# Head 1 value preparation split into tile halves and spread over mask steps, with new signal counts for the value and packing semaphores

A Trainium2 kernel in raw Bass, reviewed for correctness before it was run.

## The reference

~~~python
import numpy as np
import jax
import jax.numpy as jnp
def _softmax(x, axis=-1):
    return jax.nn.softmax(x, axis=axis)
def _gelu(x):
    return jax.nn.gelu(x, approximate=True)
def _silu(x):
    return jax.nn.silu(x)
def _sigmoid(x):
    return jax.nn.sigmoid(x)
def _layernorm(x, axis=-1, eps=1e-5):
    m = jnp.mean(x, axis=axis, keepdims=True)
    v = jnp.var(x, axis=axis, keepdims=True)
    return (x - m) / jnp.sqrt(v + eps)
def _scatter_add(tgt, idx, src, axis=0):
    return tgt.at[idx].add(src)
def _segment_sum(src, seg, n):
    return jax.ops.segment_sum(src, seg, n)
kernel_name = 'mk_adj_resnorm_d2_adj_512_10e2f9'
def setup_inputs(seed: int = 0):
    np.random.seed(seed)
    _w = jnp.asarray
    def _rec_inputs():
        import jax
        import jax.numpy as jnp
        _gk = jax.random.key(seed)
        x = -0.0005207 + 1.001 * jax.random.normal(jax.random.fold_in(_gk, 1), (16, 1024, 512), jnp.float32)
        _w = (1.0 + jnp.arange(1024, dtype=jnp.float32)) ** -0.5
        _w = _w / _w.mean()
        _pij = jnp.clip(0.015625 * _w[:, None] * _w[None, :], 0.0, 1.0)
        _a = jax.random.uniform(jax.random.fold_in(_gk, 2), (16, 1024, 1024)) < _pij
        _a = jnp.logical_or(_a, jnp.eye(1024, dtype=bool))
        _af = _a.astype(jnp.float32)
        adj = _af
        return x, adj
    x, adj = _rec_inputs()
    def _L0_gnn_setup():
        import jax, jax.numpy as jnp
        import numpy as np
        N = 4096
        F_IN = 512
        UNITS = 64
        HEADS = 8
        NEG_BIG = -10000000000.0
        key = jax.random.key(seed)
        ks = jax.random.split(key, 7)
        X = jax.random.normal(ks[0], (1, N, F_IN), dtype=jnp.float32)
        A = (jax.random.uniform(ks[1], (1, N, N)) < 0.008).astype(jnp.float32)
        A = jnp.maximum(A, jnp.eye(N, dtype=jnp.float32)[None])
        glorot = lambda k, shp: jax.random.uniform(k, shp, jnp.float32, -1.0, 1.0) * jnp.sqrt(6.0 / (shp[-2] + shp[-1]))
        W = glorot(ks[2], (HEADS, F_IN, UNITS))
        b = jnp.zeros((HEADS, UNITS), dtype=jnp.float32)
        a_self = glorot(ks[3], (HEADS, UNITS, 1))[..., 0]
        a_neigh = glorot(ks[4], (HEADS, UNITS, 1))[..., 0]
        return {'X': X, 'A': A, 'W': W, 'b': b, 'a_self': a_self, 'a_neigh': a_neigh}
    _L0_gnn_all = _L0_gnn_setup()
    _L0_gnn_in = {k: v for k, v in _L0_gnn_all.items() if k in ('W', 'b', 'a_self', 'a_neigh', )}
    del _L0_gnn_all
    def _L1_gnn_setup():
        import jax, jax.numpy as jnp
        import numpy as np
        EPS = 1e-06
        key = jax.random.key(seed)
        k1, k2, k3 = jax.random.split(key, 3)
        B, N, F, O = (8, 4096, 512, 512)
        x = jax.random.normal(k1, (B, N, F), dtype=jnp.float32)
        adj = jax.random.uniform(k2, (B, N, N), dtype=jnp.float32)
        W = jax.random.normal(k3, (O, 2 * F), dtype=jnp.float32) * (1.0 / np.sqrt(2 * F))
        return {'x': x, 'adj': adj, 'W': W}
    _L1_gnn_all = _L1_gnn_setup()
    _L1_gnn_in = {k: v for k, v in _L1_gnn_all.items() if k in ('W', )}
    del _L1_gnn_all
    return {
        "x": x,
        "adj": adj,
        "L0_gnn_W": _L0_gnn_in["W"],
        "L0_gnn_b": _L0_gnn_in["b"],
        "L0_gnn_a_self": _L0_gnn_in["a_self"],
        "L0_gnn_a_neigh": _L0_gnn_in["a_neigh"],
        "L1_gnn_W": _L1_gnn_in["W"],
    }
def reference(x, adj, L0_gnn_W, L0_gnn_b, L0_gnn_a_self, L0_gnn_a_neigh, L1_gnn_W):
    import jax
    import jax.numpy as jnp
    def _L0_gnn_ref(X, A, W, b, a_self, a_neigh):
        import jax, jax.numpy as jnp
        import numpy as np
        N = 4096
        F_IN = 512
        UNITS = 64
        HEADS = 8
        NEG_BIG = -10000000000.0
        feats = jnp.einsum('bnf,hfu->bhnu', X, W)
        e_self = jnp.einsum('bhnu,hu->bhn', feats, a_self)
        e_neigh = jnp.einsum('bhnu,hu->bhn', feats, a_neigh)
        dense = e_self[..., :, None] + e_neigh[..., None, :]
        dense = jax.nn.leaky_relu(dense, negative_slope=0.2)
        dense = dense + NEG_BIG * (1.0 - A[:, None, :, :])
        att = jax.nn.softmax(dense, axis=-1)
        out = jnp.einsum('bhij,bhju->bhiu', att, feats) + b[None, :, None, :]
        out = out.transpose(0, 2, 1, 3).reshape(X.shape[0], X.shape[1], HEADS * UNITS)
        return jax.nn.relu(out)
    def _L1_gnn_ref(x, adj, W):
        import jax, jax.numpy as jnp
        import numpy as np
        EPS = 1e-06
        deg = jnp.sum(adj, axis=-1, keepdims=True)
        agg = jnp.einsum('bij,bjf->bif', adj, x) / jnp.maximum(deg, EPS)
        cat = jnp.concatenate([x, agg], axis=2)
        out = jnp.einsum('bnf,of->bno', cat, W)
        return jax.nn.relu(out)
    x = _layernorm(x + _L0_gnn_ref(x, adj, L0_gnn_W, L0_gnn_b, L0_gnn_a_self, L0_gnn_a_neigh), axis=-1)
    x = _layernorm(x + _L1_gnn_ref(x, adj, L1_gnn_W), axis=-1)
    return x
_drawn_inputs = setup_inputs
def setup_inputs(seed=0):
    import zlib
    import numpy as np
    out = dict(_drawn_inputs(seed))
    spreads = {'L0_gnn_b': (0.0, 0.1)}
    factors = {}
    for name, (base, spread) in spreads.items():
        noise = np.random.default_rng([zlib.crc32(name.encode()), seed]).standard_normal(out[name].shape)
        drawn = base * np.exp(spread * noise) if base else spread * noise
        out[name] = jnp.asarray(drawn.astype(out[name].dtype))
    for name, factor in factors.items():
        out[name] = (out[name] * factor).astype(out[name].dtype)
    return out
~~~

## The kernel before

This version passed the check below.

Parts that the change does not touch are left out, as marked.

~~~python
from contextlib import ExitStack
import concourse.bass as bass
from concourse import mybir
F32 = mybir.dt.float32
F32R = mybir.dt.float32r
BF16 = mybir.dt.bfloat16
F16 = mybir.dt.float16
F8 = mybir.dt.float8e4
U16 = mybir.dt.uint16
ALU = mybir.AluOpType
ACT = mybir.ActivationFunctionType
AX = mybir.AxisListType
P = 128
LN_EPS = 1e-5
DEG_EPS = 1e-6
SLOPE = 0.2
STEP = 2.0 ** 100
X1_SCALE = 2.0 ** 11
MASK_SLOTS = 8
STEP_SLOTS = 4
PARTS = 3
EDGE = 0x00C0
UPPER_UNIT = 2.0 ** -9
LOWER_UNIT = -2.0
class Signal:
    def __init__(self, sem, per_batch):
        self.sem, self.per_batch = sem, per_batch
    def at(self, batch, count):
        assert 0 < count <= self.per_batch
        return batch * self.per_batch + count
def gat_sage_kernel(nc, x, adj, gat_w, gat_b, gat_self, gat_neigh, sage_w, out):
    B, N, D = x.shape
    H, _, U = gat_w.shape
    T = N // P
    KC = D // P
    HALF = T // 2
    U1 = U + 1
    HU = H * U
    SC = 2 * H
    BANK = 512
    TPB = BANK // P
    QPB = 3
    GROUPS = (T + QPB - 1) // QPB
    AGG_BANKS = ((0, 1, 2, 6), (7, 3, 0, 1))
    O1_BANKS = (4, 6)
    EARLY = 4
    WORD_SLOTS = 3
    PACKED_FROM = 1
    X1_SLOTS = 4
    SC_BANKS = (6, 5)
    WORDS_AT = {0: (0,), 1: (1,), 2: (2,), 4: (3, 4), 5: (5,), 6: (6,)}
    W1_BANKS = (2, 3)
    XT_BANKS = (6, 7, 6, 7, 0, 1, 0, 1)
    FT_BANKS = (0, 1, 4, 5, 4, 6, 4, 5)
    MAX_BANK = 3
    TURN_AT = (10, 13, 18, 21)
    FIRST, SECOND = slice(0, HALF), slice(HALF, T)
    VALUES_AT = {(h - 1) * T + (4 if h > 1 else 6): h for h in range(1, H)}
    CHAIN = 4 + 4 * T
    with ExitStack() as ctx:
        def sb(name, shape, dt):
            return ctx.enter_context(nc.sbuf_tensor(name, shape, dt))
        def sem(name):
            return ctx.enter_context(nc.semaphore(name))
        ident = sb("ident", [P, P], F32)
        ones16 = sb("ones16", [SC, P], F32)
        bias_bc = sb("bias_bc", [P, HU], F32)
        w0h = sb("w0h", [P, KC, HU], F32R)
        w0l = sb("w0l", [P, KC, HU], F32R)
        wah_wide = sb("wah_wide", [P, (KC - 1) * SC + P], F32R)
        wal_wide = sb("wal_wide", [P, (KC - 1) * SC + P], F32R)
        wah, wal = (w[:, 0:KC * SC].rearrange("p (c n) -> p c n", c=KC) for w in (wah_wide, wal_wide))
        w1h = sb("w1h", [P, 2 * KC, D], F32R)
        w1l = sb("w1l", [P, 2 * KC, D], F32R)
        xs = sb("xs", [P, T, D], F32)
        x1_parts = sb("x1_parts", [P, T, 2, D], F16)
        x1h, x1l = x1_parts[:, :, 0], x1_parts[:, :, 1]
        pool32 = x1_parts[:, :, :, :].rearrange("p t k d -> p (t k d)").bitcast(F32)
        ROW = 72
        HEAD = 2 * T * ROW
        HALF_HEAD = T * U1
        def head_of(words):
            return words.rearrange("p (k t u) -> p k t u", k=2, t=T)[:, :, :, 0:U1]
        val32 = [head_of(pool32[:, 0:HEAD]), head_of(pool32[:, T * D - HEAD:T * D])]
        lower = pool32[:, HEAD:HEAD + HALF_HEAD].rearrange("p (t u) -> p t u", u=U1)
        feat = sb("feat", [P, T, H, U1], F32)
        trh = sb("trh", [P, KC, HALF * P], F32R)
        trl = sb("trl", [P, KC, HALF * P], F32R)
# ... lines 89 to 91 left out
        ROW_BF = U1 + 1
        rows_bf = sb("rows_bf", [P, PARTS, 4 * T * ROW_BF], BF16)
        packed = rows_bf[:, :, :].rearrange(
            "p r (s k t u) -> p r s k t u", s=2, k=2, t=T)[:, :, :, :, :, 0:U1]
        adj_word = rows_bf[:, :, :].rearrange("p r n -> p (r n)")[:, 0:WORD_SLOTS * N].bitcast(U16).rearrange(
            "p (s n) -> p s n", s=WORD_SLOTS)
# ... lines 98 to 104 left out
        x1t_l = sb("x1t_l", [P, KC, P], F32R)
        step = sb("step", [P, STEP_SLOTS, N], U16)
        tail_x = step[:, :, :].rearrange("p s n -> p (s n)").bitcast(F32).rearrange("p (t d) -> p t d", t=HALF)
        mask = sb("mask", [P, MASK_SLOTS, N], U16)
        rest_words = [sb(f"rest32_{i}", [P, HEAD], F32) for i in range(2)]
        rest32 = [head_of(words[:]) for words in rest_words]
        def x1_turned_at(t):
            halves = rest_words[t // 2 % 2][:, :].bitcast(U16)
            return halves[:, t % 2 * 2 * D:(t % 2 + 1) * 2 * D].rearrange("p (k n) -> p k n", n=P)
        def x1_turned_part(t, part):
            return x1_turned_at(t)[:, part * KC:(part + 1) * KC, :].bitcast(F16)
        def upper_half(words):
            return words.bitcast(BF16).rearrange("p k t (u z) -> p k t u z", z=2)[:, :, :, :, 1]
        val = [(upper_half(val32[i]), upper_half(rest32[i]), packed[:, 2, i]) for i in range(2)]
        sc_nat = sb("sc_nat", [P, T, SC], F32)
        nmax16 = sb("nmax16", [SC, 2], F32)
# ... lines 121 to 152 left out
        a_bc = z
        wa32 = key_w[:, 0].rearrange("p t h -> p (t h)").rearrange("p (c n) -> p c n", c=KC)
        sage_raw = xs[:, :, :].rearrange("p t d -> p (t d)").rearrange("p (c f) -> p c f", c=KC)
        six = ctx.enter_context(nc.psum_tensor("six", [P, 6 * BANK], F32))
        bank = [six[:, k * BANK:(k + 1) * BANK] for k in range(6)]
        pair = ctx.enter_context(nc.psum_tensor("pair", [P, 2 * BANK], F32))
# ... lines 159 to 179 left out
        sc_ps = signal("sc_ps", 2)
        sc_f32 = signal("sc_f32", 2)
        nat_ps = signal("nat_ps", 1)
        nat_sb = signal("nat_sb", 1)
        first_max = signal("first_max", 1)
        first_diag = signal("first_diag", 1)
        diag_ok = signal("diag_ok", 1)
        max_ps = signal("max_ps", 1)
        weights_in = signal("weights_in", 3)
        weights = signal("weights", 3)
        qry_ok = signal("qry_ok", 1)
        ones_ok = signal("ones_ok", 1)
        chain = signal("chain", CHAIN)
        s_stored = signal("s_stored", 2 * 16)
        s_in = [signal(f"s_in{i}", 16 * H // 2) for i in range(2)]
        stepped = signal("stepped", H * T)
        masked = signal("masked", H * T)
        mask_used = signal("mask_used", H * (T - 1))
        val_f32 = signal("val_f32", H + 1)
        val_rest = signal("val_rest", H + 1)
        val_p2 = signal("val_p2", H + 1)
        val_packed = signal("val_packed", 2 * (H - PACKED_FROM))
        sums_ps = signal("sums_ps", H * GROUPS)
        lower_ok = signal("lower_ok", H * GROUPS)
        head_ok = signal("head_ok", H * GROUPS)
        deg_row = signal("deg_row", T)
        deg_max = signal("deg_max", 1)
        rdeg_ok = signal("rdeg_ok", 1)
        rden_ok = signal("rden_ok", 2)
        ln0_norm = signal("ln0_norm", T)
        ln0_sum = signal("ln0_sum", T)
        ln0_mv = signal("ln0_mv", T)
        ln0_sd = signal("ln0_sd", T)
        ln0_nb = signal("ln0_nb", T)
        x1_ok = signal("x1_ok", T)
        x1_hi = signal("x1_hi", T)
        x1_lo = signal("x1_lo", T)
        agg_ps = signal("agg_ps", 2 * KC)
        aggt_hi = signal("aggt_hi", 2 * KC)
        aggt_lo = signal("aggt_lo", 2 * KC)
# ... lines 220 to 232 left out
        y_ok = signal("y_ok", T)
        def rows(v):
            return v.rearrange("h u -> (h u)").partition_broadcast(P)
        s_dram = nc.dram_tensor("self_scores", [H, N], F32, kind="Internal").ap()
        def col(c):
            return slice(c * P, (c + 1) * P)
        N_CONST = 6
        block = ctx.enter_context(nc.Block())
        @block.sync
        def _(sp):
# ... lines 243 to 248 left out
            for t in range(1, HALF):
                load_lead(0, t)
            sp.dma_start(a_bc[:, 0, :], rows(gat_self)).then_inc(w_in[1], 16)
            sp.dma_start(a_bc[:, 1, :], rows(gat_neigh)).then_inc(w_in[1], 16)
            sp.dma_start(bias_bc[:, :], rows(gat_b)).then_inc(w_in[2], 16)
            sp.sem_inc(y_stored[0], 16)
            sp.sem_inc(y_stored[1], 16)
# ... lines 256 to 306 left out
            for b in range(B - 1):
# ... lines 308 to 323 left out
                for t in range(HALF, T):
                    load_tail(b + 1, t)
                sp.wait_ge(sums_ps.sem, sums_ps.at(b, H * GROUPS))
                for t in (2, 3):
                    load_adj(b + 1, t)
# ... lines 329 to 358 left out
        def _(pool):
# ... lines 360 to 369 left out
            for b in range(B):
                def norm(t):
                    if t >= 2:
                        pool.wait_ge(ln0_sum.sem, ln0_sum.at(b, t - 1))
                    pool.tensor_tensor(z[:, t % 2].rearrange("p (h u) -> p h u", h=H), feat[:, t, :, 0:U],
                                       rden[:, t, :].unsqueeze(2).broadcast_to([P, H, U]),
                                       ALU.mult).then_inc(ln0_norm.sem, 1)
                def x1_low(t):
                    pool.wait_ge(x1_ok.sem, x1_ok.at(b, t + 1))
                    pool.tensor_tensor(x1l[:, t, :], xs[:, t, :], x1h[:, t, :], ALU.subtract).then_inc(x1_lo.sem, 1)
                pool.wait_ge(rden_ok.sem, rden_ok.at(b, 1))
                pool.wait_ge(ln0_norm.sem, ln0_norm.at(b, 1))
# ... lines 382 to 390 left out
        def _(act):
            def copy(o, i, scale=1.0):
                return act.activation(o, i, ACT.Copy, scale=scale)
            def w1_high(c):
                act.wait_ge(w1_ps, c + 1)
                copy(w1h[:, c, :], bank[W1_BANKS[c % 2]][:]).then_inc(w1_hi, 1)
            def x_high(b, t):
                act.wait_ge(xt_ps.sem, xt_ps.at(b, t + 1))
                copy(trh[:, :, col(t % HALF)],
                     bank[XT_BANKS[t]][:].rearrange("p (k n) -> p k n", k=KC)).then_inc(xt_hi.sem, 1)
            def adj_words(b, t):
# ... lines 402 to 406 left out
                act.activation(adj_word[:, t % WORD_SLOTS], adj_rows_at(t), ACT.Copy, scale=float(EDGE),
                               accum_out=deg_sum[:, t:t + 1]).then_inc(deg_row.sem, 1)
            def score_rows(b, i):
                act.wait_ge(sc_ps.sem, sc_ps.at(b, i + 1))
                half = slice(i * HALF * P, (i + 1) * HALF * P)
                copy(sc_row[:, half], bank[SC_BANKS[i]][0:SC, :]).then_inc(sc_f32.sem, 1)
            def batch(b, more):
                def make_step(g):
                    h, jt = divmod(g, T)
                    if g >= STEP_SLOTS:
                        act.wait_ge(masked.sem, masked.at(b, g - STEP_SLOTS + 1))
                    if jt == 0:
                        loaded = s_in[h % 2]
                        act.wait_ge(loaded.sem, loaded.at(b, 16 * (h // 2 + 1)))
                    act.activation(step[:, g % STEP_SLOTS], s_bc[:, h % 2], ACT.Sigmoid, scale=STEP,
                                   bias=n_step[:, jt, h:h + 1]).then_inc(stepped.sem, 1)
                def pack_values(h):
                    for part, made in enumerate((val_f32, val_rest)):
                        act.wait_ge(made.sem, made.at(b, h + 2))
                        copy(packed[:, part, h % 2], val[h % 2][part]).then_inc(val_packed.sem, 1)
                def weight_exp(o, a, k):
                    act.wait_ge(weights_in.sem, weights_in.at(b, 3))
                    act.activation(o, a[:], ACT.Exp, scale=k).then_inc(weights.sem, 1)
                score_rows(b, 1)
                weight_exp(key_w[:, 0], dn, 1.0)
                weight_exp(key_w[:, 1], dn, SLOPE)
                weight_exp(qry_exp[:], ts_hi, SLOPE - 1.0)
                act.activation(warm[:], eps[:, 0:1], ACT.Sigmoid)
                for g in range(H * T):
                    if g - STEP_SLOTS - 1 in VALUES_AT and VALUES_AT[g - STEP_SLOTS - 1] >= PACKED_FROM:
                        pack_values(VALUES_AT[g - STEP_SLOTS - 1])
                    make_step(g)
                    if more and g - 9 in TURN_AT:
                        if g - 9 == TURN_AT[0]:
                            act.wait_ge(ft_ps.sem, ft_ps.at(b, T))
                        x_high(b + 1, TURN_AT.index(g - 9))
                def x1_parts_of(t):
                    act.wait_ge(ln0_nb.sem, ln0_nb.at(b, t + 1))
                    act.activation(x1h[:, t, :], xs[:, t, :], ACT.Identity, bias=nb[:, t:t + 1],
                                   scale=rs[:, t:t + 1]).then_inc(x1_hi.sem, 1)
                    act.wait_ge(x1_hi.sem, x1_hi.at(b, t + 1))
                    act.activation(xs[:, t, :], xs[:, t, :], ACT.Identity, bias=nb[:, t:t + 1],
                                   scale=rs[:, t:t + 1]).then_inc(x1_ok.sem, 1)
                def x1t_high(t):
                    x1_landed(act, b, t)
                    if t >= 1:
                        act.wait_ge(o1_ps.sem, o1_ps.at(b, t))
                    copy(x1t_h[:], x1_turned_part(t, 0)).then_inc(x1t_hi.sem, 1)
                for t in range(T):
                    act.wait_ge(ln0_mv.sem, ln0_mv.at(b, t + 1))
                    act.activation(sd[:, t:t + 1], mv[:, t, 1:2], ACT.Sqrt, bias=eps[:, 0:1],
                                   scale=1.0 / X1_SCALE ** 2).then_inc(ln0_sd.sem, 1)
                    x1_parts_of(t)
                    if more and t == 1:
                        score_rows(b + 1, 0)
                    if t == 5:
                        x1t_high(0)
                def agg_high(half):
                    for f in range(KC):
                        act.wait_ge(agg_ps.sem, agg_ps.at(b, half * KC + f + 1))
                        copy(trh[:, f, :], bank[AGG_BANKS[half][f]][:]).then_inc(aggt_hi.sem, 1)
                def by_degree(t):
                    if t == 0:
                        act.wait_ge(rdeg_ok.sem, rdeg_ok.at(b, 1))
                    act.wait_ge(o2_ps.sem, o2_ps.at(b, t + 1))
                    if t >= 2:
                        act.wait_ge(o_sum.sem, o_sum.at(b, t - 1))
                    copy(o2s[:, t % 2], bank[2][:], rdeg[:, t:t + 1]).then_inc(o2_sb.sem, 1)
                def ln1_root(t):
                    act.wait_ge(ln1_mv.sem, ln1_mv.at(b, t + 1))
# ... lines 477 to 480 left out
                for t in range(T):
                    if more and t >= HALF + 1:
                        act.wait_ge(o2_ps.sem, o2_ps.at(b, t))
                        x_high(b + 1, t - 1)
                    if more and t == T - 1:
                        adj_words(b + 1, 7)
                        act.wait_ge(o2_ps.sem, o2_ps.at(b, T))
# ... lines 488 to 493 left out
                    if t >= 1:
                        ln1_root(t - 1)
                    if more and t == 0:
                        act.wait_ge(rdeg_ok.sem, rdeg_ok.at(b, 1))
                        all_turned(act, b)
                    for row in WORDS_AT.get(t, ()) if more else ():
                        adj_words(b + 1, row)
                ln1_root(T - 1)
# ... lines 502 to 516 left out
        def _(dve):
            dve.wait_ge(w_in[0], 16 * KC)
            dve.tensor_copy(w0h[:], w_raw).then_inc(w_ready, 1)
            dve.wait_ge(w_ready, 1)
            dve.tensor_tensor(w0l[:], w_raw, w0h[:].bitcast(F32), ALU.subtract).then_inc(w_ready, 1)
            def attention_weights():
                dve.wait_ge(w_in[1], 32)
                dve.wait_ge(consts, N_CONST)
                for k in range(2):
                    if k:
                        dve.wait_ge(wa_step, 2)
                    dve.tensor_tensor(prod, w_raw, a_bc[:, k, :].unsqueeze(1).broadcast_to([P, KC, HU]),
                                      ALU.mult).then_inc(wa_step, 1)
                    dve.wait_ge(wa_step, 2 * k + 1)
                    dve.tensor_reduce(wa32[:, :, k * H:(k + 1) * H], prod.rearrange("p c (h u) -> p c h u", h=H),
                                      AX.X, ALU.add).then_inc(wa_step, 1)
                dve.wait_ge(wa_step, 4)
                dve.tensor_copy(wah, wa32[:]).then_inc(w_ready, 1)
                dve.wait_ge(w_ready, 3)
                dve.tensor_tensor(wal, wa32[:], wah.bitcast(F32),
                                  ALU.subtract).then_inc(w_ready, 1)
            def w1_low(c):
                dve.wait_ge(w1_hi, c + 1)
                dve.tensor_tensor(w1l[:, c, :], bank[W1_BANKS[c % 2]][:], w1h[:, c, :].bitcast(F32),
                                  ALU.subtract).then_inc(w1_lo, 1)
            def value_parts(b, h, tiles=slice(0, T)):
                count = 1 if tiles.stop == HALF else h + 2
                n = tiles.stop - tiles.start
                first, second, last = (part[:, :, tiles] for part in val[h % 2])
                whole, rest = val32[h % 2][:, :, tiles], rest32[h % 2][:, :, tiles]
                if h >= 2:
                    dve.wait_ge(sums_ps.sem, sums_ps.at(b, (h - 1) * GROUPS))
                dve.tensor_tensor(whole, feat[:, tiles, h, :].unsqueeze(1).broadcast_to([P, 2, n, U1]),
                                  key_w[:, :, tiles, h:h + 1].to_broadcast([P, 2, n, U1]),
                                  ALU.mult).then_inc(val_f32.sem, 1)
                dve.wait_ge(val_f32.sem, val_f32.at(b, count))
                dve.tensor_tensor(rest, whole, first, ALU.subtract).then_inc(val_rest.sem, 1)
                dve.wait_ge(val_rest.sem, val_rest.at(b, count))
                dve.tensor_tensor(last, rest, second, ALU.subtract).then_inc(val_p2.sem, 1)
            def head_sums(b, h, k0, k1):
                q0, q1 = k0 * QPB, min(T, k1 * QPB)
                n = q1 - q0
                at = 3 * (h % 2) + k0
                sums = six[:, at * BANK:(at + k1 - k0) * BANK].rearrange("p (g c) -> p g c", c=BANK)[
                    :, :, 0:min(n, QPB) * 2 * U1].rearrange("p g (q k u) -> p g q k u", k=2, u=U1)
                def split(v):
                    return v.rearrange("p (g q) u -> p g q u", g=k1 - k0)
                scaled = split(lower[:, q0:q1])
                factor = split(qry_w[:, q0:q1, h:h + 1]).to_broadcast([P, k1 - k0, n // (k1 - k0), U1])
                dve.wait_ge(sums_ps.sem, sums_ps.at(b, h * GROUPS + k1))
                dve.tensor_tensor(scaled, sums[:, :, :, 1, :], factor, ALU.mult).then_inc(lower_ok.sem, k1 - k0)
                dve.wait_ge(lower_ok.sem, lower_ok.at(b, h * GROUPS + k1))
                dve.tensor_tensor(split(feat[:, q0:q1, h, :]), sums[:, :, :, 0, :], scaled,
                                  ALU.add).then_inc(head_ok.sem, k1 - k0)
            def ones_column(b):
                dve.memset(feat[:, :, :, U:U1], 1.0).then_inc(ones_ok.sem, 1)
            def x_low(b, t):
                dve.wait_ge(xt_hi.sem, xt_hi.at(b, t + 1))
                c = t % HALF
                dve.tensor_tensor(trl[:, :, col(c)], bank[XT_BANKS[t]][:].rearrange("p (k n) -> p k n", k=KC),
                                  trh[:, :, col(c)].bitcast(F32), ALU.subtract).then_inc(xt_lo.sem, 1)
            def feature_rows(b, t):
                dve.wait_ge(ft_ps.sem, ft_ps.at(b, t + 1))
                dve.tensor_tensor(feat[:, t, :, 0:U], bank[FT_BANKS[t]][:].rearrange("p (h u) -> p h u", h=H),
                                  bias_bc[:].rearrange("p (h u) -> p h u", h=H), ALU.add).then_inc(ft_sb.sem, 1)
            def first_maximum(b):
# ... lines 583 to 585 left out
                dve.tensor_scalar(diag_first[:], ident[0:SC, 0:SC], nmax16[:, 0:1], None,
                                  ALU.mult).then_inc(first_diag.sem, 1)
            def batch(b, more):
                steps = [0]
# ... lines 590 to 596 left out
                dve.scalar_tensor_tensor(out=diag16[:], in0=ident[0:SC, 0:SC], scalar=nmax16[:, 1:2], in1=diag_first[:],
                                         op0=ALU.mult, op1=ALU.max).then_inc(diag_ok.sem, 1)
                feature_rows(b, 4)
                dve.wait_ge(nat_ps.sem, nat_ps.at(b, 1))
# ... lines 601 to 605 left out
                dve.wait_ge(chain.sem, chain.at(b, steps[0]))
                n_of = nmax[:, H:SC].unsqueeze(1).broadcast_to([P, T, H])
                dve.tensor_tensor(dn[:], sc_nat[:, :, H:SC], n_of, ALU.subtract).then_inc(weights_in.sem, 1)
                dve.tensor_tensor(ts[:], sc_nat[:, :, 0:H], n_of, ALU.add).then_inc(chain.sem, tick())
                dve.tensor_scalar(n_step[:], sc_nat[:, :, H:SC], STEP, None, ALU.mult).then_inc(weights_in.sem, 1)
                dve.wait_ge(chain.sem, chain.at(b, steps[0]))
                dve.tensor_scalar(ts_hi[:], ts[:], 0.0, None, ALU.max).then_inc(weights_in.sem, 1)
# ... lines 613 to 615 left out
                dve.wait_ge(ones_ok.sem, ones_ok.at(b, 1))
                value_parts(b, 0, FIRST)
                all_turned(dve, b)
                def mask_word(g):
                    h, jt = divmod(g, T)
                    dve.wait_ge(stepped.sem, stepped.at(b, g + 1))
                    if g >= MASK_SLOTS:
                        h0, j0 = divmod(g - MASK_SLOTS, T)
                        if j0 == T - 1:
                            dve.wait_ge(sums_ps.sem, sums_ps.at(b, (h0 + 1) * GROUPS))
                        else:
                            dve.wait_ge(mask_used.sem, mask_used.at(b, h0 * (T - 1) + j0 + 1))
                    dve.tensor_tensor(mask[:, g % MASK_SLOTS], adj_t[:, jt, :], step[:, g % STEP_SLOTS],
                                      ALU.logical_shift_left).then_inc(masked.sem, 1)
                mask_word(0)
                feature_rows(b, 6)
                mask_word(1)
                feature_rows(b, 7)
                for s in range(2):
                    dve.wait_ge(y_stored[s], b * (16 * T // 2) + 16)
                mask_word(2)
                mask_word(3)
                dve.wait_ge(ft_sb.sem, ft_sb.at(b, T))
                value_parts(b, 0, SECOND)
                mask_word(4)
                mask_word(5)
                dve.wait_ge(weights.sem, weights.at(b, 3))
                dve.tensor_scalar(qry_w[:], qry_exp[:], UPPER_UNIT / LOWER_UNIT, None,
                                  ALU.mult).then_inc(qry_ok.sem, 1)
                for g in range(6, H * T):
                    h, jt = divmod(g, T)
                    mask_word(g)
                    if more and g - 7 in TURN_AT:
                        x_low(b + 1, TURN_AT.index(g - 7))
                    if jt == 3 and h >= 1:
                        if h == 1:
                            dve.wait_ge(qry_ok.sem, qry_ok.at(b, 1))
                        head_sums(b, h - 1, 0, 2)
                        head_sums(b, h - 1, 2, 3)
                    if g in VALUES_AT:
                        value_parts(b, VALUES_AT[g])
                dve.wait_ge(head_ok.sem, head_ok.at(b, (H - 1) * GROUPS))
                dve.reciprocal(rden[:, :, 0:H - 1].unsqueeze(3), feat[:, :, 0:H - 1, U:U1]).then_inc(chain.sem, tick())
                def last_head_rows(i, tiles):
                    dve.wait_ge(head_ok.sem, head_ok.at(b, (H - 1) * GROUPS + (1 if i == 0 else GROUPS)))
                    dve.reciprocal(rden[:, tiles, H - 1:H].unsqueeze(3),
                                   feat[:, tiles, H - 1:H, U:U1]).then_inc(rden_ok.sem, 1)
                head_sums(b, H - 1, 0, 1)
                last_head_rows(0, slice(0, QPB))
                dve.wait_ge(chain.sem, chain.at(b, steps[0]))
                dve.wait_ge(rden_ok.sem, rden_ok.at(b, 1))
                dve.tensor_tensor(z[:, 0].rearrange("p (h u) -> p h u", h=H), feat[:, 0, :, 0:U],
                                  rden[:, 0, :].unsqueeze(2).broadcast_to([P, H, U]),
                                  ALU.mult).then_inc(ln0_norm.sem, 1)
                def ln0_residual(t):
                    dve.wait_ge(x_in[t].sem, x_in[t].at(b, 16))
                    dve.wait_ge(ln0_norm.sem, ln0_norm.at(b, t + 1))
                    dve.scalar_tensor_tensor(out=xs[:, t, :], in0=z[:, t % 2], scalar=0.0, in1=xs[:, t, :],
                                             op0=ALU.max, op1=ALU.add).then_inc(ln0_sum.sem, 1)
                def ln0_stats(t):
# ... lines 676 to 679 left out
                def ln0_factors(t):
# ... lines 681 to 683 left out
                    dve.scalar_tensor_tensor(out=nb[:, t:t + 1], in0=mv[:, t, 0:1], scalar=-1.0, in1=rs[:, t:t + 1],
                                             op0=ALU.mult, op1=ALU.mult).then_inc(ln0_nb.sem, 1)
                def x1t_low(t):
                    x1_landed(dve, b, t)
# ... lines 688 to 691 left out
                for t in range(T):
# ... lines 693 to 698 left out
                    if t == 0:
                        dve.wait_ge(deg_row.sem, deg_row.at(b, T))
                        dve.tensor_scalar(degc[:], deg_sum[:], EDGE * DEG_EPS, LOWER_UNIT / EDGE, ALU.max,
                                          ALU.mult).then_inc(deg_max.sem, 1)
                        dve.wait_ge(deg_max.sem, deg_max.at(b, 1))
                        dve.reciprocal(rdeg[:], degc[:]).then_inc(rdeg_ok.sem, 1)
                    if t == 1:
                        last_head_rows(1, slice(QPB, T))
                    if more and t == 1:
                        first_maximum(b + 1)
                    if more and 2 <= t < 2 + HALF:
                        feature_rows(b + 1, t - 2)
                    if t == 6:
# ... lines 712 to 731 left out
                def ln1_end(t):
# ... lines 733 to 737 left out
                    dve.tensor_scalar(y_out[:, s], z[:, s], mv1[:, s, 0:1], rs1[:, s:s + 1],
                                      ALU.subtract, ALU.mult).then_inc(y_ok.sem, 1)
                def agg_low(half):
                    for f in range(KC):
                        dve.wait_ge(aggt_hi.sem, aggt_hi.at(b, half * KC + f + 1))
                        dve.tensor_tensor(trl[:, f, :], bank[AGG_BANKS[half][f]][:], trh[:, f, :].bitcast(F32),
                                          ALU.subtract).then_inc(aggt_lo.sem, 1)
                agg_low(0)
                x1t_low(1)
# ... lines 747 to 772 left out
        def _(pe):
            def mm(o, l, r, start, stop):
                return pe.matmul(o, l, r, start=start, stop=stop, skip_group_check=True)
            def turn_w1(f):
# ... lines 777 to 780 left out
                ins.then_inc(w1_ps, 1)
            def split_product(o, lh, ll, rh, rl, first=True, last=True):
                n = len(lh)
                for k in range(n):
# ... lines 785 to 795 left out
            def features(b, t, chunks=range(KC)):
# ... lines 797 to 801 left out
                ins = split_product(bank[FT_BANKS[t]][:], [trh[:, k, col(c)] for k in chunks],
                                    [trl[:, k, col(c)] for k in chunks], [w0h[:, k, :] for k in chunks],
                                    [w0l[:, k, :] for k in chunks], first=0 in chunks, last=KC - 1 in chunks)
                if KC - 1 in chunks:
                    ins.then_inc(ft_ps.sem, 1)
# ... lines 807 to 812 left out
            def batch(b, more):
# ... lines 814 to 831 left out
                def key_tile(h, jt, queries):
# ... lines 833 to 835 left out
                    sides = (high_bytes(words), low_bytes(words))
                    parts = val[h % 2]
                    if h >= PACKED_FROM:
                        parts = [packed[:, part, h % 2] for part in range(PARTS)]
                    for q in queries:
                        k, i = divmod(q, QPB)
                        for kind in range(2):
                            at = (2 * i + kind) * U1
                            for part in range(PARTS):
                                ins = mm(bank[3 * (h % 2) + k][:, at:at + U1],
                                         sides[kind][:, col(q)],
                                         parts[part][:, kind, jt, :],
                                         jt == 0 and i == 0 and kind == 0 and part == 0,
                                         jt == T - 1)
                        if jt == T - 1 and (i == QPB - 1 or q == T - 1):
                            ins.then_inc(sums_ps.sem, 1)
                    if jt < T - 1 and q == T - 1:
                        ins.then_inc(mask_used.sem, 1)
                features(b, 6)
                features(b, 7)
                for h in range(H):
                    pe.wait_ge(val_p2.sem, val_p2.at(b, h + 2 if h else 1))
                    if h >= PACKED_FROM:
                        pe.wait_ge(val_packed.sem, val_packed.at(b, 2 * (h - PACKED_FROM + 1)))
                    if h >= 2:
                        pe.wait_ge(head_ok.sem, head_ok.at(b, (h - 1) * GROUPS))
                    for jt in range(T):
                        if more and h * T + jt in TURN_AT:
                            turn_x(b + 1, TURN_AT.index(h * T + jt))
                        if h == 0 and jt == HALF:
                            pe.wait_ge(val_p2.sem, val_p2.at(b, 2))
                        if h < H - 1 or jt < T - EARLY:
                            key_tile(h, jt, range(T))
                        elif jt == T - 1:
                            for queries in (range(0, QPB), range(QPB, T)):
                                for late_jt in range(T - EARLY, T):
                                    key_tile(h, late_jt, queries)
                if more:
                    scores(b + 1, 0)
                    features(b + 1, 0)
                    features(b + 1, 1)
                    pe.wait_ge(head_ok.sem, head_ok.at(b, H * GROUPS))
                    features(b + 1, 2)
                    features(b + 1, 3)
                    pe.wait_ge(sc_f32.sem, sc_f32.at(b + 1, 1))
                def aggregate(half, f, jt, part):
                    r = (x1h, x1l)[part]
                    ins = mm(bank[AGG_BANKS[half][f]][:], r[:, jt, col(f)],
                             low_bytes(adj_t[:, jt])[:, half * HALF * P:(half + 1) * HALF * P],
                             jt == 0 and part == 0, jt == T - 1 and part == 1)
                    if jt == T - 1 and part == 1:
                        ins.then_inc(agg_ps.sem, 1)
                def own(t):
# ... lines 889 to 895 left out
                def neighbours(t):
                    if t == 0:
                        pe.wait_ge(aggt_lo.sem, aggt_lo.at(b, KC))
                    else:
                        pe.wait_ge(o2_sb.sem, o2_sb.at(b, t))
                    at = col(t % HALF)
                    for k in range(KC):
                        if t == HALF:
                            pe.wait_ge(aggt_lo.sem, aggt_lo.at(b, KC + k + 1))
                        ins = split_product(bank[2][:], [trh[:, k, at]], [trl[:, k, at]], [w1h[:, KC + k, :]],
                                            [w1l[:, KC + k, :]], first=k == 0, last=k == KC - 1)
                    ins.then_inc(o2_ps.sem, 1)
                def aggregate_first(jt, part):
                    part_ok = (x1_hi, x1_lo)[part]
                    pe.wait_ge(part_ok.sem, part_ok.at(b, jt + 1))
                    if jt == 0 and part == 0:
                        for half, f in ((0, 2), (0, 3), (1, 0), (1, 1)):
                            aggregate(half, f, jt, part)
                        if more:
                            pe.wait_ge(ft_sb.sem, ft_sb.at(b + 1, 2))
                        aggregate(0, 0, jt, part)
                        aggregate(0, 1, jt, part)
                        return
                    for f in range(KC):
                        aggregate(0, f, jt, part)
                    for f in range(2):
                        aggregate(1, f, jt, part)
                for jt in range(T):
                    aggregate_first(jt, 0)
                    aggregate_first(jt, 1)
                    if jt == 4:
                        if more:
                            pe.wait_ge(ft_sb.sem, ft_sb.at(b + 1, HALF))
                        else:
                            pe.wait_ge(head_ok.sem, head_ok.at(b, H * GROUPS))
                        own(0)
                for t in range(T):
# ... lines 933 to 961 left out
_INS = ["x", "adj", "L0_gnn_W", "L0_gnn_b", "L0_gnn_a_self", "L0_gnn_a_neigh", "L1_gnn_W"]
def kernel(**inputs):
# ... lines 964 to 969 left out
    for name in _INS:
        a = _np.ascontiguousarray(inputs[name])
        arrays[f"in_{name}_dram"] = a
        args.append(nc.dram_tensor(f"in_{name}_dram", a.shape, _mybir.dt.from_np(a.dtype), kind="ExternalInput").ap())
    out = nc.dram_tensor("out_0_dram", inputs["x"].shape, _mybir.dt.float32, kind="ExternalOutput").ap()
# ... lines 975 to 978 left out
~~~

## The change

The change spreads the three VectorE passes that build head 1's bf16 value parts over six consecutive mask steps, one pass on one half of the tiles at a time. This avoids a single long burst after step 6. ScalarE packs the first two parts half by half, and TensorE starts head 1 once the first half is ready and waits for the second half at `jt == HALF`. Heads 2 to 7 keep the whole-head passes and packing, and the signal counts are renumbered for the extra half.

~~~diff
--- before.py
+++ after.py
@@ -54,9 +54,10 @@
     FT_BANKS = (0, 1, 4, 5, 4, 6, 4, 5)
     MAX_BANK = 3
     TURN_AT = (10, 13, 18, 21)
     FIRST, SECOND = slice(0, HALF), slice(HALF, T)
-    VALUES_AT = {(h - 1) * T + (4 if h > 1 else 6): h for h in range(1, H)}
+    VALUES_AT = {(h - 1) * T + 4: h for h in range(2, H)}
+    HALVES_AT = {T - 3 + i: divmod(i, PARTS) for i in range(2 * PARTS)}
     CHAIN = 4 + 4 * T
     with ExitStack() as ctx:
         def sb(name, shape, dt):
             return ctx.enter_context(nc.sbuf_tensor(name, shape, dt))
@@ -194,12 +195,12 @@
         s_in = [signal(f"s_in{i}", 16 * H // 2) for i in range(2)]
         stepped = signal("stepped", H * T)
         masked = signal("masked", H * T)
         mask_used = signal("mask_used", H * (T - 1))
-        val_f32 = signal("val_f32", H + 1)
-        val_rest = signal("val_rest", H + 1)
-        val_p2 = signal("val_p2", H + 1)
-        val_packed = signal("val_packed", 2 * (H - PACKED_FROM))
+        val_f32 = signal("val_f32", H + 2)
+        val_rest = signal("val_rest", H + 2)
+        val_p2 = signal("val_p2", H + 2)
+        val_packed = signal("val_packed", 2 * H)
         sums_ps = signal("sums_ps", H * GROUPS)
         lower_ok = signal("lower_ok", H * GROUPS)
         head_ok = signal("head_ok", H * GROUPS)
         deg_row = signal("deg_row", T)
@@ -421,10 +422,15 @@
                     act.activation(step[:, g % STEP_SLOTS], s_bc[:, h % 2], ACT.Sigmoid, scale=STEP,
                                    bias=n_step[:, jt, h:h + 1]).then_inc(stepped.sem, 1)
                 def pack_values(h):
                     for part, made in enumerate((val_f32, val_rest)):
-                        act.wait_ge(made.sem, made.at(b, h + 2))
+                        act.wait_ge(made.sem, made.at(b, h + 3))
                         copy(packed[:, part, h % 2], val[h % 2][part]).then_inc(val_packed.sem, 1)
+                def pack_half(i, part):
+                    made = (val_f32, val_rest)[part]
+                    tiles = (FIRST, SECOND)[i]
+                    act.wait_ge(made.sem, made.at(b, 3 + i))
+                    copy(packed[:, part, 1, :, tiles], val[1][part][:, :, tiles]).then_inc(val_packed.sem, 1)
                 def weight_exp(o, a, k):
                     act.wait_ge(weights_in.sem, weights_in.at(b, 3))
                     act.activation(o, a[:], ACT.Exp, scale=k).then_inc(weights.sem, 1)
                 score_rows(b, 1)
@@ -432,10 +438,13 @@
                 weight_exp(key_w[:, 1], dn, SLOPE)
                 weight_exp(qry_exp[:], ts_hi, SLOPE - 1.0)
                 act.activation(warm[:], eps[:, 0:1], ACT.Sigmoid)
                 for g in range(H * T):
-                    if g - STEP_SLOTS - 1 in VALUES_AT and VALUES_AT[g - STEP_SLOTS - 1] >= PACKED_FROM:
-                        pack_values(VALUES_AT[g - STEP_SLOTS - 1])
+                    behind = g - STEP_SLOTS - 1
+                    if behind in VALUES_AT:
+                        pack_values(VALUES_AT[behind])
+                    if behind in HALVES_AT and HALVES_AT[behind][1] < PARTS - 1:
+                        pack_half(*HALVES_AT[behind])
                     make_step(g)
                     if more and g - 9 in TURN_AT:
                         if g - 9 == TURN_AT[0]:
                             act.wait_ge(ft_ps.sem, ft_ps.at(b, T))
@@ -538,22 +547,28 @@
             def w1_low(c):
                 dve.wait_ge(w1_hi, c + 1)
                 dve.tensor_tensor(w1l[:, c, :], bank[W1_BANKS[c % 2]][:], w1h[:, c, :].bitcast(F32),
                                   ALU.subtract).then_inc(w1_lo, 1)
+            def value_pass(b, h, tiles, part):
+                count = 2 * h + (1 if tiles.stop == HALF else 2) if h < 2 else h + 3
+                n = tiles.stop - tiles.start
+                first, second, last = (rows[:, :, tiles] for rows in val[h % 2])
+                whole, rest = val32[h % 2][:, :, tiles], rest32[h % 2][:, :, tiles]
+                if part == 0:
+                    if h >= 2:
+                        dve.wait_ge(sums_ps.sem, sums_ps.at(b, (h - 1) * GROUPS))
+                    dve.tensor_tensor(whole, feat[:, tiles, h, :].unsqueeze(1).broadcast_to([P, 2, n, U1]),
+                                      key_w[:, :, tiles, h:h + 1].to_broadcast([P, 2, n, U1]),
+                                      ALU.mult).then_inc(val_f32.sem, 1)
+                elif part == 1:
+                    dve.wait_ge(val_f32.sem, val_f32.at(b, count))
+                    dve.tensor_tensor(rest, whole, first, ALU.subtract).then_inc(val_rest.sem, 1)
+                else:
+                    dve.wait_ge(val_rest.sem, val_rest.at(b, count))
+                    dve.tensor_tensor(last, rest, second, ALU.subtract).then_inc(val_p2.sem, 1)
             def value_parts(b, h, tiles=slice(0, T)):
-                count = 1 if tiles.stop == HALF else h + 2
-                n = tiles.stop - tiles.start
-                first, second, last = (part[:, :, tiles] for part in val[h % 2])
-                whole, rest = val32[h % 2][:, :, tiles], rest32[h % 2][:, :, tiles]
-                if h >= 2:
-                    dve.wait_ge(sums_ps.sem, sums_ps.at(b, (h - 1) * GROUPS))
-                dve.tensor_tensor(whole, feat[:, tiles, h, :].unsqueeze(1).broadcast_to([P, 2, n, U1]),
-                                  key_w[:, :, tiles, h:h + 1].to_broadcast([P, 2, n, U1]),
-                                  ALU.mult).then_inc(val_f32.sem, 1)
-                dve.wait_ge(val_f32.sem, val_f32.at(b, count))
-                dve.tensor_tensor(rest, whole, first, ALU.subtract).then_inc(val_rest.sem, 1)
-                dve.wait_ge(val_rest.sem, val_rest.at(b, count))
-                dve.tensor_tensor(last, rest, second, ALU.subtract).then_inc(val_p2.sem, 1)
+                for part in range(PARTS):
+                    value_pass(b, h, tiles, part)
             def head_sums(b, h, k0, k1):
                 q0, q1 = k0 * QPB, min(T, k1 * QPB)
                 n = q1 - q0
                 at = 3 * (h % 2) + k0
@@ -638,8 +653,9 @@
                 dve.wait_ge(ft_sb.sem, ft_sb.at(b, T))
                 value_parts(b, 0, SECOND)
                 mask_word(4)
                 mask_word(5)
+                value_pass(b, 1, FIRST, 0)
                 dve.wait_ge(weights.sem, weights.at(b, 3))
                 dve.tensor_scalar(qry_w[:], qry_exp[:], UPPER_UNIT / LOWER_UNIT, None,
                                   ALU.mult).then_inc(qry_ok.sem, 1)
                 for g in range(6, H * T):
@@ -653,8 +669,11 @@
                         head_sums(b, h - 1, 0, 2)
                         head_sums(b, h - 1, 2, 3)
                     if g in VALUES_AT:
                         value_parts(b, VALUES_AT[g])
+                    if g in HALVES_AT:
+                        i, part = HALVES_AT[g]
+                        value_pass(b, 1, (FIRST, SECOND)[i], part)
                 dve.wait_ge(head_ok.sem, head_ok.at(b, (H - 1) * GROUPS))
                 dve.reciprocal(rden[:, :, 0:H - 1].unsqueeze(3), feat[:, :, 0:H - 1, U:U1]).then_inc(chain.sem, tick())
                 def last_head_rows(i, tiles):
                     dve.wait_ge(head_ok.sem, head_ok.at(b, (H - 1) * GROUPS + (1 if i == 0 else GROUPS)))
@@ -853,18 +872,20 @@
                         ins.then_inc(mask_used.sem, 1)
                 features(b, 6)
                 features(b, 7)
                 for h in range(H):
-                    pe.wait_ge(val_p2.sem, val_p2.at(b, h + 2 if h else 1))
+                    pe.wait_ge(val_p2.sem, val_p2.at(b, 2 * h + 1 if h < 2 else h + 3))
                     if h >= PACKED_FROM:
-                        pe.wait_ge(val_packed.sem, val_packed.at(b, 2 * (h - PACKED_FROM + 1)))
+                        pe.wait_ge(val_packed.sem, val_packed.at(b, 2 * h))
                     if h >= 2:
                         pe.wait_ge(head_ok.sem, head_ok.at(b, (h - 1) * GROUPS))
                     for jt in range(T):
                         if more and h * T + jt in TURN_AT:
                             turn_x(b + 1, TURN_AT.index(h * T + jt))
-                        if h == 0 and jt == HALF:
-                            pe.wait_ge(val_p2.sem, val_p2.at(b, 2))
+                        if h < 2 and jt == HALF:
+                            pe.wait_ge(val_p2.sem, val_p2.at(b, 2 * h + 2))
+                            if h == 1:
+                                pe.wait_ge(val_packed.sem, val_packed.at(b, 4))
                         if h < H - 1 or jt < T - EARLY:
                             key_tile(h, jt, range(T))
                         elif jt == T - 1:
                             for queries in (range(0, QPB), range(QPB, T)):
~~~

## The check

The check is the build for the chip, then a run in the instruction-level simulator with its race detector on. The run must end, and the outputs must be finite and agree with the reference within bounds. The ways it can end:

A. it passes
B. a data race: two accesses to the same memory (SBUF, PSUM or DRAM) that nothing orders, a PSUM bank conflict among them
C. a semaphore race: a wait that different increments can meet, or an increment or clear that is not ordered with a wait and can change what the wait sees
D. deadlock or hang: instructions wait on each other for ever, whether the build finds the cycle, the simulator stops, or the run times out
E. NaN or inf turns up in an output or on the way
F. wrong values: finite, but they differ from the reference by more than the check allows
G. a read of memory that was never written or still holds another tile's data, or an access out of bounds
H. the build refuses the kernel: no space, an operand or instruction that the hardware rules do not allow, or a check of the builder such as low-precision accumulation
I. the chip stops the program with an error

## The review, before the run

Here T = 8, H = 8, HALF = 4 and PARTS = 3. `HALVES_AT` is {5:(0,0), 6:(0,1), 7:(0,2), 8:(1,0), 9:(1,1), 10:(1,2)}, and `VALUES_AT` is {12:2, 20:3, 28:4, 36:5, 44:6, 52:7}.

**VectorE value counts: safe.** Key 5 lies before `range(6, H * T)`, and the explicit `value_pass(b, 1, FIRST, 0)` covers it. Each of the three value semaphores gets 2 + 2 + 6 = 10 = `H + 2` increments per batch. The `count` formula gives 1, 2, 3, 4 for heads 0 and 1, then 5 to 10. TensorE's `val_p2` waits (1, 2, 3, 4, then `h + 3`) agree.

**Inputs of the early pass: safe.** `value_parts(b, 0, SECOND)` has already read the same two `key_w` planes, and `ft_sb.at(b, T)` has been waited for. The later `weights.at(b, 3)` wait protects `qry_exp`.

**ScalarE packing: safe by itself.** `pack_half` runs before `make_step` at g = 10, 11, 13 and 14, and waits for count 3 or 4. `pack_values` waits for `h + 3`. Slices are `[P, 2, 4, 65]` on both sides. The `adj_word` bytes under `packed` are free, since VectorE passes `all_turned(dve, b)` before raising `val_f32` to 3.

**Deadlock: none found.** ScalarE's wait at g = 14 needs VectorE through step 9. TensorE's wait at tile 12 needs ScalarE just before step 14, which needs `masked` only through step 9. Mask slots reach back to tile 0 of head 0.

**val_packed: the place that deserves the least trust.** Head 1 used to add 2 increments and now adds 4. Heads 2 to 7 add 2 each, for 16 in all, which matches `signal("val_packed", 2 * H)`. The cumulative count when a head is fully packed is therefore:
- head 1: 2 for the first half, 4 for both halves
- head 2: 6
- head 3: 8
- head 7: 16

In general head h ≥ 2 needs `2 * h + 2`. TensorE waits `val_packed.at(b, 2 * h)`: 4 for head 2, 6 for head 3, 14 for head 7. Each of these is already met by the preceding head's packing, and no wait ever asks for 16.

Other ordering does not close this gap for head 2.
- ScalarE runs `pack_values(2)` when `behind` = 12, so before `make_step(17)` and after `make_step(16)`.
- Head 2's first key tile is g = 16. Its mask needs only `stepped` for g = 16, which precedes the packing.
- `val_p2` count 5 comes from VectorE after step 12 and does not depend on ScalarE's copies.
- `head_ok` count 3 comes from `head_sums(b, 0, ...)` at g = 11.

So TensorE's matmuls on `packed[:, 0, 0]` and `packed[:, 1, 0]` at tile 16 are unordered with ScalarE's two copies into the same bytes. The same gap appears at tiles 24, 32, 40, 48 and 56. From tile 1 of each head, ScalarE's program order and the mask chain may hide it, but never for tile 0.

ScalarE may run ahead often enough to give right numbers, but a happens-before race detector does not depend on that. If TensorE did win, batch 0 would find old adjacency words in the part of `packed` that tile 0 reads. The offsets there reach 2112 + 528 + 65 = 2705, below 3 × 1024 = 3072. That data is finite but wrong, not NaN.

**Reverse direction.** Overwriting slot `h % 2` is still ordered: the value pass waits for `sums_ps` of head h − 2 before `val_f32`, and ScalarE waits for that signal. VectorE's rewrite of `val32[0]` for head 4 used to be ordered behind ScalarE's packing of head 2 by TensorE's wait. Now it is ordered through the mask chain.

**Build, PSUM and numerics.** Bank use, matmul start flags and arithmetic are unchanged. Half-tile access patterns of this form were already used on VectorE for head 0.

Chances: A 6%, B 85%, C 2%, D 2%, E 1%, F 2%, G 1%, H 1%, I 0%.

Forecast: B.

## The result

The version failed with a data race.

~~~text
RaceCondition: Single-core race (core 0)
READ(rows_bf) without proper synchronization with prior op WRITE(rows_bf) which is Activation instruction #52, but this READ is only synchronized with Activation instructions through #51.
Prior Instruction I-2574 : ACT Activation wait:S[val_f32]>=5 out=[dt.bfloat16@rows_bf_set:[[6336, 128], [66, 16], [1, 65]]] in=[dt.bfloat16@x1_parts_set+1:[[8192, 128], [144, 16], [2, 65]], 0, 1, 0] func=ActivationFunctionType.Copy  update:S[val_packed]++1
Current Instruction I-19072 :  PE Matmult wait:S[masked]>=17 out=[dt.float32@six_set:[[3072, 128], [1, 65]]] in=[dt.bfloat16@rows_bf_set:[[6336, 128], [1, 65]], dt.float8e4@mask_set+1:[[16384, 128], [2, 128]]] start_tensor_calc=True stop_tensor_calc=False tile_size=(128, 128) tile_position=(0, 0) 
~~~

## The repair

A later version passed the same check. Against the failing version:

~~~diff
--- before.py
+++ after.py
@@ -869,19 +869,19 @@
                         if jt == T - 1 and (i == QPB - 1 or q == T - 1):
                             ins.then_inc(sums_ps.sem, 1)
                     if jt < T - 1 and q == T - 1:
                         ins.then_inc(mask_used.sem, 1)
                 features(b, 6)
                 features(b, 7)
                 for h in range(H):
                     pe.wait_ge(val_p2.sem, val_p2.at(b, 2 * h + 1 if h < 2 else h + 3))
                     if h >= PACKED_FROM:
-                        pe.wait_ge(val_packed.sem, val_packed.at(b, 2 * h))
+                        pe.wait_ge(val_packed.sem, val_packed.at(b, 2 * h + 2 if h > 1 else 2))
                     if h >= 2:
                         pe.wait_ge(head_ok.sem, head_ok.at(b, (h - 1) * GROUPS))
                     for jt in range(T):
                         if more and h * T + jt in TURN_AT:
                             turn_x(b + 1, TURN_AT.index(h * T + jt))
                         if h < 2 and jt == HALF:
                             pe.wait_ge(val_p2.sem, val_p2.at(b, 2 * h + 2))
                             if h == 1:
                                 pe.wait_ge(val_packed.sem, val_packed.at(b, 4))
~~~

## Why

**The fault.** The change gives head 1 four increments of `val_packed` instead of two. `pack_half` runs four times for head 1: two parts on each of two tile halves. TensorE's wait for later heads was not moved up to match:

`pe.wait_ge(val_packed.sem, val_packed.at(b, 2 * h))`

With `PACKED_FROM = 1`, the old form `2 * (h - PACKED_FROM + 1)` also equals `2 * h`. The line was rewritten, but its value for every head stayed the same.

Within a batch, the counts after each head is fully packed and the count waited for are:

| head | count when packed | wait in the failing version |
|---|---|---|
| 1 | 4 (2 after its first half) | 2, then 4 at `jt == HALF` |
| 2 | 6 | 4 |
| 3 | 8 | 6 |
| 7 | 16 | 14 |

From head 2 on, the preceding head's packing alone satisfies the wait.

**How the message comes about.**
- The write waits for `S[val_f32]>=5`. In `pack_values` the wait is `h + 3`, so this is head 2 of batch 0, part 0. Its output is the start of `rows_bf`, which is `packed[:, 0, 0]`.
- The read waits for `S[masked]>=17`. That is mask step g = 16, which is head 2, `jt` 0. Its operand starts at the same place in `rows_bf`, and `start_tensor_calc=True` fits the first matmul of a bank.
- In ScalarE's loop, `pack_values(2)` runs when `behind` is 12, so at the top of trip g = 17. `make_step(16)` is the instruction just before it, since no `x_high` falls at g = 16.
- The chain `stepped` → VectorE → `masked` therefore orders the matmul after `make_step(16)` and no further. This fits "only synchronized with Activation instructions through #51" against a write that is #52. That #51 is `make_step(16)` is read from the code order, because the message does not name it.

The other two waits do not help. `val_p2` count 5 comes from VectorE after step 12. `head_ok` count 3 comes from `head_sums(b, 0, ...)` at g = 11. Neither depends on the copies.

The message names one pair. By the code, the `val_rest` copy of head 2 and tile 0 of heads 3 to 7 have the same gap, because `pack_values(h)` runs at the top of trip 8h + 1. From tile 8h + 1 the mask chain does cover the copies.

**The repair.** One line changes:

`pe.wait_ge(val_packed.sem, val_packed.at(b, 2 * h + 2 if h > 1 else 2))`

Head 2 now waits for 6 and head 7 for 16, the exact counts after their second copies. ScalarE is the only engine shown raising this semaphore, and it does so in program order, so the wait cannot be met before head h's two copies are done. Head 1 keeps 2 and its separate wait for 4.

This cures the fault, since it restores the missing order between producer and consumer. The rest of the change (`HALVES_AT`, `value_pass`, `pack_half`, the signal sizes, the `val_p2` counts) stayed as it was in the version that passed.

**Not settled.** No run shows whether the matmul would have read old bytes in the simulator's timing, nor what the output error would have been.

## On a chip

It could do harm on a chip: nothing else orders the tile 0 matmuls after ScalarE's copies, so TensorE may multiply with what the slot held before: for head 2 in batch 0 finite adjacency words by the code's offsets, for heads 3 to 7 the parts of head h - 2. The Trainium skill's architecture page, "Trainium Architecture — The Big Picture", says that engines run independently and that unsynchronised access to the same memory is a real hazard. Whether the timing would ever let TensorE get there first was not run.

## The review in hindsight

The review was right in letter and place. What decided it was tabulating cumulative counts per head and setting them beside the wait: head h ≥ 2 needs `2 * h + 2`, TensorE waits for `2 * h`, and "no wait ever asks for 16". It then closed the other routes by placing `pack_values(2)` after `make_step(16)` and before `make_step(17)`, and by tracing `val_p2` and `head_ok`. That leaves TensorE's tile 16 unordered with head 2's copies, and the tool reported the first of these copies against a matmul of that tile.

Two small points could have been sharper. The review says of tile 1 onward that the mask chain "may hide it". The code settles this: step 8h + 1 follows both copies on ScalarE, so from that tile the copies are ordered. It also did not point out that the old expression has the same value `2 * h` when `PACKED_FROM` is 1, which shows at a glance that the wait did not move while the increments did.

## What to carry to other kernels

When one producer step is split into several and each part raises the same counting semaphore, every later wait on that semaphore must shift by the extra increments. Tabulate the cumulative count after each item beside the count each consumer asks for. If the largest wait falls short of the per-batch total, here 14 against 16, look for a consumer that is satisfied by its predecessor's increments. An assertion that a count lies within the total does not catch a wait that is too small.
